# A change to a kernel

A Trainium2 kernel in Tile. Each change is traced through the code before it is run; then its result is given, and at the end why.

## The inputs

From the reference program:

~~~python
kernel_name = 'mk_recurrent_d1_jaxref_r8_1856e0'
~~~

The reference program's inputs, by name, type and shape:

~~~text
L0_attn_x: float32 [2, 1024, 512]
L0_attn_w_qkv: float32 [1536, 512]
L0_attn_b_qkv: float32 [1536]
L0_attn_w_out: float32 [512, 512]
L0_attn_b_out: float32 [512]
L0_ffn_w_gate: float32 [8, 170, 64]
L0_ffn_w_up: float32 [8, 170, 64]
L0_ffn_w_down: float32 [8, 64, 170]
~~~

## The kernel

This version passes the check below. Parts that the changes do not touch are left out, as marked.

~~~python
from contextlib import ExitStack
import numpy as np
import concourse.bass as bass
import concourse.tile as tile
from concourse import mybir
from concourse.masks import make_identity
from concourse._compat import with_exitstack
F32 = mybir.dt.float32
F32R = mybir.dt.float32r
BF16 = mybir.dt.bfloat16
AF = mybir.ActivationFunctionType
ALU = mybir.AluOpType
AX = mybir.AxisListType
PSUM = bass.MemoryType.PSUM
DRAM = bass.MemoryType.DRAM
P = 128
B, S, D = 2, 1024, 512
NT = B * S
H, HD = 32, 16
NG = H // 4
KD = D // P
C8, H8 = D // 8, 170
HID = 8 * H8
NM = (HID + P - 1) // P
EPS = 1e-5
BIG = 1e30
ROW_M, ROW_A = 16, 17
NR = 128
# ... lines 29 to 40 left out
    for (j, i, k), sign in s.items():
        assert (i, k) not in terms
# ... lines 43 to 45 left out
TERMS = octonion_terms()
@with_exitstack
def kernel_body(
# ... lines 49 to 55 left out
    bv: bass.AP,
    bo: bass.AP,
    wg: bass.AP,
    wu: bass.AP,
    wd: bass.AP,
    cmask: bass.AP,
    calibi: bass.AP,
    conehot: bass.AP,
    csel: bass.AP,
# ... lines 65 to 262 stand in the diff
    vp = ctx.enter_context(tc.tile_pool(name="vp", bufs=2))
# ... lines 264 to 276 stand in the diff
        for n in range(2):
            nc.sync.dma_start(
                out=t[:, n].rearrange("p k w h e -> p (k w h e)"), in_=wqk[2 * gp[1] + n]
            )
        wq_raw[gp] = t
    def compact_wq(gp):
        t = wq_raw.pop(gp)
        w = wqp.tile([P, KD, 2, P], F32, tag="wq", name=f"wq_{gp[0]}_{gp[1]}")
        for n in range(2):
            for k in range(KD):
                nc.gpsimd.tensor_copy(
                    w[:, k, :, n * 64 : (n + 1) * 64].rearrange("p w (h d) -> p w h d", d=HD),
# ... lines 289 to 298 stand in the diff
                out=bqk_sb[n * 64 + i * HD : n * 64 + (i + 1) * HD, :, :],
                in_=bqk[i * 32 : i * 32 + HD, :].rearrange(
# ... lines 301 to 314 stand in the diff
    nc.gpsimd.memset(mask16, 0.0)
    nc.gpsimd.affine_select(
        out=mask16,
        in_=mask16,
        pattern=[[1, P]],
        compare_op=ALU.is_ge,
        fill=-BIG,
# ... lines 322 to 344 stand in the diff
            if kt == 0 and c == 0:
                v = vp.tile([P, 8, 16 * VC + 16], F32, tag="v", name=f"v_{b}_{hh}")
                v_tiles[b, hh] = v
                nc.gpsimd.memset(v, 1.0)
            if c == 0:
                box[kt] = ps_m.tile([P, 512], F32, tag="m", name=f"pv_{b}_{hh}_{kt}")
            ps = box[kt]
            pe(
                nc.tensor.matmul(
                    ps[:, 0:256],
                    lhsT=xnT[:, c, b * S + kt * P : b * S + (kt + 1) * P],
                    rhs=wv_sb[:, c, hh * 256 : (hh + 1) * 256],
                    start=(c == 0),
                    stop=(c == KD - 1),
                )
            )
            if c == KD - 1:
                nc.vector.tensor_tensor(
                    v_tiles[b, hh][:, kt, 0 : 16 * VC].rearrange("p (h e) -> p h e", e=VC)[
                        :, :, 0:HD
                    ],
                    ps[:, 0:256].rearrange("p (h d) -> p h d", d=HD),
                    bv_sb[:, hh * 256 : (hh + 1) * 256].rearrange("p (h d) -> p h d", d=HD),
                    ALU.add,
                )
        return [
            (1024, lambda kt=kt, c=c: product(kt, c), "v" if c == KD - 1 else None)
            for kt in range(8)
            for c in range(KD)
        ]
    def qk_items(b, gp):
        box = {}
        def product(which, c, kt):
            if (which, c, kt) == (0, 0, 0):
                compact_wq((b, gp))
                parts[b, gp] = [
                    spill.tile([2, P, S], F32, tag=f"sp{w}", name=f"sp_{b}_{gp}_{w}")
                    for w in range(2)
                ]
                n = b * NP + gp + 1
                if n < B * NP:
                    load_wq((n // NP, n % NP))
            if kt == 0:
                box["ps"] = ps_m.tile([P, 512], F32, tag="m", name=f"pqk_{b}_{gp}_{which}_{c}")
            ps = box["ps"]
            pe(
                nc.tensor.matmul(
                    ps,
                    lhsT=wq_tiles[b, gp][:, kt, which, :],
                    rhs=xnT[:, kt, b * S + c * 512 : b * S + (c + 1) * 512],
                    start=(kt == 0),
                    stop=(kt == KD - 1),
                )
            )
            if kt < KD - 1:
                return
            bias = bqk_sb[:, which, gp : gp + 1]
            st = stg.tile([P, 2, 512], F32R, tag="st", name=f"st_{b}_{gp}_{which}_{c}")
            nc.scalar.activation(st[:, 0, :], ps, AF.Identity, bias=bias)
            nc.vector.scalar_tensor_tensor(
                st[:, 1, :], ps, bias, st[:, 0, :].bitcast(F32), ALU.add, ALU.subtract
            )
            nc.sync.dma_start(
                out=parts[b, gp][which][:, :, c * 512 : (c + 1) * 512].rearrange(
                    "l p n -> p l n"
                ),
                in_=st.bitcast(F32),
            )
        return [
            (2048, lambda w=w, c=c, kt=kt: product(w, c, kt), "qk" if kt == KD - 1 else None)
            for w in range(2)
            for c in range(2)
            for kt in range(KD)
        ]
    def heads(t, l, g, first, n):
        lo = (g % 2) * 64
        return t[l, lo : lo + 64, first : first + n].rearrange("(h d) n -> d h n", d=HD)
    def fill_k(b, g, half):
# ... lines 423 to 428 left out
        nc.sync.dma_start(
            out=k[64:66].bitcast(F32),
            in_=al_dram[:, 4 * g : 4 * g + 4, half * 512 : half * 512 + 512],
        )
    def fill_q(b, g, half):
        q = q_of(b, g, half)
        for r in range(4):
            nc.sync.dma_start(
                out=q[r * HD : (r + 1) * HD].bitcast(F32),
# ... lines 438 to 444 stand in the diff
                tiles["mx"] = wk.tile([P, 4, 4], F32, tag="mx", name=f"mx_{b}_{g}_{qc}")
                tiles["part"] = wk.tile([P, 16], F32, tag="part", name=f"mp_{b}_{g}_{qc}")
            t = 4 * qc + tl
            n = 512 if c < qc else (tl + 1) * P
            ps = ps_x.tile([P, 512], F32, tag="x", name=f"s1_{b}_{g}_{t}_{c}_{i}")
# ... lines 450 to 456 stand in the diff
                )
            )
            pm = tiles["part"][:, tl * 4 + i : tl * 4 + i + 1]
            if c < qc:
                nc.vector.tensor_reduce(pm, ps, AX.X, ALU.max)
                return
            scr = wk.tile([P, 512], F32, tag="scr", name=f"scr_{b}_{g}_{t}_{i}", bufs=1)
            nc.vector.tensor_tensor_reduce(
                out=scr[:, :n],
                in0=ps[:, :n],
                in1=mask[:, 512 - n : 512],
                scale=1.0,
# ... lines 469 to 485 left out
    def place_max(b, g, qc, tiles):
        q = q_of(b, g, qc)
        ps = ps_m.tile([P, 512], F32, tag="m", name=f"pm_{b}_{g}_{qc}")
        for tl in range(4):
            pe(
                nc.tensor.transpose(
                    ps[0:8, tl * P : (tl + 1) * P],
                    tiles["rm"][:, tl].rearrange("p h l -> p (h l)"),
                    ident,
                )
            )
# ... lines 497 to 503 stand in the diff
    p_tiles, po_tiles = {}, {}
    def width(qc, kt):
        return 512 - max(0, kt * P - qc * 512)
    def exp_step(b, g, qc, kt, i):
        q, k = q_of(b, g, qc), k_of(b, g, kt // 4)
        if i == 0:
            p_tiles[b, g, qc, kt] = pp.tile(
                [P, 4, 512], F32, tag="p", name=f"p_{b}_{g}_{qc}_{kt}"
            )
        w = width(qc, kt)
        ps = ps_e.tile([P, 512], F32, tag="e", name=f"s2_{b}_{g}_{qc}_{kt}_{i}")
# ... lines 515 to 526 left out
    def value_step(b, g, qc, kt):
        last = 4 * qc + 3
        if kt == 0:
            po_tiles[b, g, qc] = ps_o.tile([P, 512], F32, tag="po", name=f"po_{b}_{g}_{qc}")
        po = po_tiles[b, g, qc]
# ... lines 532 to 546 left out
            posb = wk.tile([P, 512], F32, tag="posb", name=f"posb_{b}_{g}_{qc}", bufs=1)
            nc.scalar.copy(posb, po)
            po_tiles[b, g, qc] = posb
    def normalise(b, g, qc):
        posb = po_tiles.pop((b, g, qc))
        o = op.tile([P, 4, 64], F32, tag="o", name=f"o_{b}_{g}_{qc}")
        pt = ps_m.tile([P, 4, 4, 32], F32, tag="m", name=f"pt_{b}_{g}_{qc}")
        for tl in range(4):
# ... lines 555 to 569 left out
        n = b * (S // P) + 4 * qc
        nc.sync.dma_start(
            out=att[n : n + 4, :, g * 64 : (g + 1) * 64].rearrange("t p n -> p t n"), in_=o
        )
    def out_items(b, qc):
        turned, fetched, box = {}, {}, {}
        def fetch(t):
            ot = wk.tile([P, D], F32, tag="ot", name=f"ot_{b}_{t}")
            nc.sync.dma_start(out=ot, in_=att[b * (S // P) + t])
# ... lines 579 to 584 stand in the diff
                    nc.tensor.transpose(
                        pt[:, c * P : (c + 1) * P],
                        ot[:, c * P : (c + 1) * P],
                        ident,
                    )
                )
            oT = wk.tile([P, KD, P], F32, tag="oT", name=f"oT_{b}_{t}")
            nc.scalar.copy(oT.rearrange("p c q -> p (c q)"), pt)
            turned[t] = oT
# ... lines 594 to 606 stand in the diff
                    lhsT=turned[t][:, c, :],
                    rhs=wo_sb[:, c, :],
                    start=(c == 0),
                    stop=(c == KD - 1),
                )
# ... lines 612 to 626 stand in the diff
            turn(t + 1)
# ... lines 628 to 641 stand in the diff
    exps = [(u, kt, i) for u in range(NU) for kt in range(4 * units[u][2] + 4) for i in range(4)]
    vals = [(u, kt) for u in range(NU) for kt in range(4 * units[u][2] + 4)]
    maxs, mtiles = [], []
    for u in range(NU):
        its, t = max_items(*units[u])
        mtiles.append(t)
        maxs += [(u, n, len(its), cost, emit) for n, (cost, emit) in enumerate(its)]
    size = [4 * (1280 + 2048 * qc) for _, _, qc in units]
    at = [sum(size[:u]) for u in range(NU + 1)]
# ... lines 651 to 657 stand in the diff
        for it in items:
            side.append((lo + (hi - lo) * done / total, ok, it))
            done += it[0]
# ... lines 661 to 695 stand in the diff
    for n in order:
        if n in seen:
            continue
        k = n
        while k > 0 and side[k - 1][2][2] is None:
            k -= 1
        while True:
            if k not in seen:
                seen.add(k)
                firsts.append(k)
            if side[k][2][2] is not None:
# ... lines 707 to 713 stand in the diff
    o_free = [0.0]
    p_ready, placed, fill_at = {}, {}, []
    link = [0.0]
    turns, norms = [], []
    HELD = 1e12
# ... lines 719 to 722 left out
    def run_act(t, cost):
        act[0] = max(act[0], t) + cost
        return act[0]
    def run_dve(t, cost):
        dve[0] = max(dve[0], t) + cost
        return dve[0]
    qk_done = []
    def try_fill():
# ... lines 731 to 744 stand in the diff
            pos = at[u] + sum(4 * width(units[u][2], k) for k in range(kt)) + i * width(
                units[u][2], kt
            )
        best = None
        def offer(ready, rank, go):
            nonlocal best
            start = max(ready, now[0])
            key = (start if start > now[0] + 60 else now[0], rank)
            if best is None or key < best[0]:
                best = (key, start, go)
        if turns:
            u, ready = turns[0]
            def go(u=u):
# ... lines 758 to 763 left out
        if norms:
            u, ready = norms[0]
            def go(u=u):
# ... lines 767 to 772 left out
        if V[0] < len(vals) and vals[V[0]] in p_ready:
            u, kt = vals[V[0]]
            def go(u=u, kt=kt):
# ... lines 776 to 778 left out
                if kt == 4 * units[u][2] + 3:
                    o_free[0] = run_act(now[0] + 100, 600)
                    norms.append((u, o_free[0] + 100))
# ... lines 782 to 784 left out
            offer(vready, 2, go)
        if S_[0] < len(side):
            due, ok, (cost, emit, kind) = side[S_[0]]
            if ok():
                def go(cost=cost, emit=emit, kind=kind):
# ... lines 790 to 795 stand in the diff
                        return
                    if kind == "v":
                        end = run_dve(now[0] + 100, 450)
                    elif kind == "qk":
                        end = run_dve(run_act(now[0] + 100, 700), 750)
                        done_qk[0] += 1
                        if done_qk[0] % 4 == 0:
                            qk_done.append(end + 4000)
                    elif kind == "t":
                        end = run_act(now[0] + 100, 600)
# ... lines 806 to 812 stand in the diff
            if fills[0] > 4 * g + 1 + 2 * units[u][2] and (n or u < 2 or u - 2 in placed):
                mpos = at[u] + (at[u + 1] - at[u]) * n / count
                def go(u=u, n=n, count=count, cost=cost, emit=emit):
                    emit()
                    M[0] += 1
                    now[0] += cost * 0.46
                    end = run_dve(now[0] + 100, cost * 1.1 + 190)
# ... lines 820 to 826 left out
        if E[0] < len(exps):
            u, kt, i = exps[E[0]]
            cell = E[0] // 4
            if u in placed and V[0] >= cell - 1:
                def go(u=u, kt=kt, i=i):
# ... lines 832 to 835 left out
                    now[0] += w * 0.46 + (100 if kt >= 4 * qc else 0)
                    end = run_act(now[0] + 100, w * 0.86 + 70)
                    take(e_free)[0] = end
# ... lines 839 to 847 stand in the diff
    pos = np.arange(1 - S, 1, dtype=np.float32)
    alibi = np.float32(4.0) * (slopes[:, None] * pos[None, :])
    onehot = np.zeros((H, NG, P), np.float32)
    for h in range(H):
        onehot[h, h // 4, 32 * (h % 4) + ROW_A] = 1.0
    mask = np.where(
# ... lines 854 to 866 left out
def _layout(i):
    a = {k: np.asarray(v) for k, v in i.items()}
    w, bias = a["L0_attn_w_qkv"], a["L0_attn_b_qkv"]
    wqk = np.zeros((NG, P, KD, 2, 4, 32), w.dtype)
# ... lines 871 to 888 left out
def kernel(**inputs):
# ... lines 890 to 893 left out
    for name, v in _layout(inputs).items():
        v = np.ascontiguousarray(v)
        arrays[f"in_{name}_dram"] = v
        args.append(
            nc.dram_tensor(
# ... lines 899 to 901 left out
    args.append(nc.dram_tensor("out_0_dram", (NT, D), F32, kind="ExternalOutput").ap())
# ... lines 903 to 906 left out
~~~

## The check

Each version is built for the chip and then run in the instruction-level simulator with its race detector on. The run must end, and the outputs must be finite and agree with the reference within bounds. A version can fail by a data race, a semaphore race, a deadlock, NaN or inf, wrong values, a read of memory that it has not written, or a refusal by the build. The simulator fills memory that was never written with NaN and refuses most reads of bytes that still belong to an earlier tile. Tile gives a tile its slot at its first write; tiles of one tag take their slots in the order in which the code first writes them, while other ready work may be reordered; a deadlock over slots is found when the kernel is built. The race detector takes semaphore waits and drains, with what follows from them, as order. Queue order serves between TensorE's matmuls and transposes, except in the row-tile case below; on another engine it does not order a compute instruction's write after an earlier compute instruction's read, whatever the distance. It also counts as data races, when nothing orders them, two engines on one PSUM bank and 32-partition quadrant, reads included; two matmuls from different row tiles of one tiling mode into one bank and quadrant; and two Pool instructions in which different Q7 cores both read or both write the same 16 partitions, the cores being counted from each operand's start partition. A wait on an engine's compute instruction covers its earlier compute instructions. Most reads of SBUF or PSUM bytes last written under another tensor's name are refused, padding included.

## Change 1, to the kernel above

~~~diff
--- before.py
+++ after.py
@@ -65,198 +65,12 @@
     out: bass.AP,
 ):
     nc = tc.nc
+    NP = NG // 2
+    VC = HD + 1
+    TT = NT // P
     const = ctx.enter_context(tc.tile_pool(name="const", bufs=1))
-    ident = const.tile([P, P], F32, name="ident")
-    make_identity(nc, ident)
-    eps = const.tile([P, 1], F32, name="eps")
-    nc.gpsimd.memset(eps, EPS)
-    xnT = const.tile([P, KD, NT], F32, name="xnT")
     dram = ctx.enter_context(tc.tile_pool(name="dram", bufs=1, space=DRAM))
-    gate = dram.tile([NT // P, P, D], F32, name="gate")
-    att = dram.tile([NT // P, P, D], F32, name="att")
-    with ExitStack() as ff:
-        wpool = ff.enter_context(tc.tile_pool(name="ffw", bufs=1))
-        mg = wpool.tile([P, KD, HID], F32R, name="mg")
-        mu = wpool.tile([P, KD, HID], F32R, name="mu")
-        md = wpool.tile([P, NM, D], F32R, name="md")
-        ones = wpool.tile([64, P], F32, name="ones")
-        nc.gpsimd.memset(ones, 1.0)
-        scale = {n: wpool.tile([P, 3], F32, name=f"sc_{n}") for n in "gud"}
-        copies = [0]
-        def signed_copy(dst, src, sign):
-            n = copies[0] % 4
-            copies[0] += 1
-            if n == 1:
-                nc.scalar.mul(dst, src, sign)
-            elif n == 3:
-                nc.gpsimd.tensor_scalar_mul(dst, src, sign)
-            else:
-                nc.vector.tensor_scalar_mul(dst, src, sign)
-        with tc.tile_pool(name="prep", bufs=2) as prep, tc.tile_pool(
-            name="xin", bufs=6
-        ) as xin, tc.tile_pool(name="nat", bufs=1) as natp, tc.tile_pool(
-            name="ps_tr", bufs=3, space=PSUM
-        ) as ps_tr, tc.tile_pool(name="ps_sum", bufs=2, space=PSUM) as ps_sum:
-            def load_weight(src, name):
-                w = prep.tile([P, HID], F32, tag="w", name=f"w_{name}", bufs=3)
-                nc.scalar.dma_start(out=w[0:64, :], in_=src)
-                nc.scalar.dma_start(out=w[64:128, :], in_=src)
-                return w
-            def ternary(w, name):
-                part = prep.tile([64, 1], F32, tag="part", name=f"part_{name}")
-                nc.vector.tensor_reduce(
-                    part, w[0:64, :], AX.X, ALU.add, apply_absolute_value=True
-                )
-                tot = ps_sum.tile([P, 1], F32, tag="tot", name=f"tot_{name}")
-                nc.tensor.matmul(tot, lhsT=ones, rhs=part, start=True, stop=True)
-                sc = scale[name]
-                n = 1.0 / (64 * HID)
-                nc.vector.tensor_scalar_mul(sc[:, 0:1], tot, n)
-                nc.vector.tensor_scalar_mul(sc[:, 1:2], sc[:, 0:1], 0.5)
-                nc.vector.tensor_scalar_mul(sc[:, 2:3], sc[:, 0:1], -0.5)
-                q = prep.tile([P, HID], F32, tag="q", name=f"q_{name}")
-                nc.vector.tensor_scalar(q, w, sc[:, 2:3], None, ALU.is_lt)
-                nc.vector.scalar_tensor_tensor(w, w, sc[:, 1:2], q, ALU.is_gt, ALU.subtract)
-            def expand_in(w, m):
-                for kt in range(KD):
-                    for k in range(8):
-                        for r in range(2):
-                            j, sign = TERMS[2 * kt + r, k]
-                            signed_copy(
-                                m[r * 64 : (r + 1) * 64, kt, k * H8 : (k + 1) * H8],
-                                w[r * 64 : (r + 1) * 64, j * H8 : (j + 1) * H8],
-                                sign,
-                            )
-            def expand_down(w):
-                nat = natp.tile([P, 4, HID], F32, name="nat")
-                for kp in range(4):
-                    for r in range(2):
-                        for i in range(8):
-                            j, sign = TERMS[i, 2 * kp + r]
-                            signed_copy(
-                                nat[r * 64 : (r + 1) * 64, kp, i * H8 : (i + 1) * H8],
-                                w[r * 64 : (r + 1) * 64, j * H8 : (j + 1) * H8],
-                                sign,
-                            )
-                for mt in range(NM):
-                    fs = min(P, HID - mt * P)
-                    pt = ps_tr.tile([P, 512], F32, tag="tr", name=f"ptd_{mt}")
-                    for kp in range(4):
-                        nc.tensor.transpose(
-                            pt[:fs, kp * P : (kp + 1) * P],
-                            nat[:, kp, mt * P : mt * P + fs],
-                            ident,
-                        )
-                    nc.scalar.copy(md[:fs, mt, :], pt[:fs, :])
-            def layer_norm(t):
-                xt = xin.tile([P, D], F32, tag="xt", name=f"xt_{t}")
-                nc.sync.dma_start(out=xt, in_=x[t * P : (t + 1) * P, :])
-                st = prep.tile([P, 6], F32, tag="st", name=f"st_{t}")
-                nc.vector.bn_stats(st, xt)
-                mv = prep.tile([P, 2], F32, tag="mv", name=f"mv_{t}")
-                nc.vector.bn_aggr(mv, st)
-                sd = prep.tile([P, 1], F32, tag="sd", name=f"sd_{t}")
-                nc.scalar.activation(sd, mv[:, 1:2], AF.Sqrt, bias=eps)
-                rs = prep.tile([P, 1], F32, tag="rs", name=f"rs_{t}")
-                nc.vector.reciprocal(rs, sd)
-                xn = xin.tile([P, D], F32, tag="xn", name=f"xn_{t}", bufs=3)
-                nc.vector.tensor_scalar(xn, xt, mv[:, 0:1], rs, ALU.subtract, ALU.mult)
-                pt = ps_tr.tile([P, KD, P], F32, tag="tr", name=f"ptx_{t}")
-                for c in range(KD):
-                    nc.tensor.transpose(pt[:, c, :], xn[:, c * P : (c + 1) * P], ident)
-                nc.scalar.copy(xnT[:, :, t * P : (t + 1) * P], pt)
-            al_dram = dram.tile([2, H, S], F32, name="al_dram")
-            al = natp.tile([H, S], F32, tag="al", name="al")
-            nc.scalar.dma_start(out=al, in_=calibi)
-            al2 = natp.tile([H, 2, S], F32R, tag="al2", name="al2")
-            nc.vector.tensor_copy(al2[:, 0, :], al)
-            nc.vector.tensor_tensor(al2[:, 1, :], al, al2[:, 0, :].bitcast(F32), ALU.subtract)
-            for n in range(2):
-                nc.sync.dma_start(out=al_dram[n], in_=al2[:, n, :].bitcast(F32))
-            wgt = load_weight(wg, "g")
-            wut = load_weight(wu, "u")
-            wdt = load_weight(wd, "d")
-            for t in range(4):
-                layer_norm(t)
-            ternary(wgt, "g")
-            ternary(wut, "u")
-            expand_in(wgt, mg)
-            expand_in(wut, mu)
-            for t in range(4, NT // P):
-                layer_norm(t)
-            ternary(wdt, "d")
-            expand_down(wdt)
-        with tc.tile_pool(name="xs", bufs=2) as xs, tc.tile_pool(
-            name="hid", bufs=3
-        ) as hid, tc.tile_pool(name="ps_g", bufs=2, space=PSUM) as ps_g, tc.tile_pool(
-            name="ps_u", bufs=2, space=PSUM
-        ) as ps_u, tc.tile_pool(name="ps_d", bufs=1, space=PSUM) as ps_d:
-            NB = NT // 512
-            halves, downs = {}, {}
-            def split(tb):
-                src = xnT[:, :, tb * 512 : (tb + 1) * 512]
-                xh = xs.tile([P, KD, 512], F32R, tag="xh", name=f"xh_{tb}")
-                xl = xs.tile([P, KD, 512], F32R, tag="xl", name=f"xl_{tb}")
-                nc.gpsimd.tensor_copy(xh, src)
-                nc.vector.tensor_tensor(xl, src, xh, ALU.subtract)
-                halves[tb] = (xh, xl)
-            def gate_up(tb, mt):
-                fs = min(P, HID - mt * P)
-                rows = slice(mt * P, mt * P + fs)
-                pg = ps_g.tile([P, 512], F32, tag="pg", name=f"pg_{tb}_{mt}")
-                pu = ps_u.tile([P, 512], F32, tag="pu", name=f"pu_{tb}_{mt}")
-                for ps, m in ((pg, mg), (pu, mu)):
-                    for kt in range(KD):
-                        for n, part in enumerate(halves[tb]):
-                            nc.tensor.matmul(
-                                ps[:fs, :],
-                                lhsT=m[:, kt, rows],
-                                rhs=part[:, kt, :],
-                                start=(kt == 0 and n == 0),
-                                stop=(kt == KD - 1 and n == 1),
-                            )
-                sg = hid.tile([P, 512], F32, tag="sg", name=f"sg_{tb}_{mt}")
-                nc.scalar.activation(sg[:fs, :], pg[:fs, :], AF.Silu, scale=scale["g"][:fs, 0:1])
-                h = hid.tile([P, 512], F32, tag="h", name=f"h_{tb}_{mt}")
-                nc.vector.scalar_tensor_tensor(
-                    h[:fs, :], pu[:fs, :], scale["u"][:fs, 0:1], sg[:fs, :], ALU.mult, ALU.mult
-                )
-                hh = hid.tile([P, 512], F32R, tag="hh", name=f"hh_{tb}_{mt}")
-                hl = hid.tile([P, 512], F32R, tag="hl", name=f"hl_{tb}_{mt}")
-                nc.scalar.copy(hh[:fs, :], h[:fs, :])
-                nc.gpsimd.tensor_tensor(hl[:fs, :], h[:fs, :], hh[:fs, :], ALU.subtract)
-                downs[tb, mt] = (hh, hl)
-            def down(tb, mt):
-                fs = min(P, HID - mt * P)
-                if mt == 0:
-                    downs[tb] = [
-                        ps_d.tile([P, 512], F32, tag=f"pd{st}", name=f"pd_{tb}_{st}")
-                        for st in range(4)
-                    ]
-                parts = downs.pop((tb, mt))
-                for st, pd in enumerate(downs[tb]):
-                    for n, part in enumerate(parts):
-                        nc.tensor.matmul(
-                            pd,
-                            lhsT=part[:fs, st * P : (st + 1) * P],
-                            rhs=md[:fs, mt, :],
-                            start=(mt == 0 and n == 0),
-                            stop=(mt == NM - 1 and n == 1),
-                        )
-                if mt == NM - 1:
-                    for st, pd in enumerate(downs[tb]):
-                        ga = hid.tile([P, 512], F32, tag="ga", name=f"ga_{tb}_{st}", bufs=2)
-                        nc.scalar.activation(ga, pd, AF.Silu, scale=scale["d"][:, 0:1])
-                        nc.sync.dma_start(out=gate[tb * 4 + st], in_=ga)
-            split(0)
-            work = [(tb, mt) for tb in range(NB) for mt in range(NM)]
-            for n, (tb, mt) in enumerate(work):
-                if mt == 4 and tb + 1 < NB:
-                    split(tb + 1)
-                gate_up(tb, mt)
-                if n:
-                    down(*work[n - 1])
-            down(*work[-1])
+    spill = ctx.enter_context(tc.tile_pool(name="spill", bufs=2, space=DRAM))
     aw = ctx.enter_context(tc.tile_pool(name="aw", bufs=1))
     wqp = ctx.enter_context(tc.tile_pool(name="wqp", bufs=1))
     stg = ctx.enter_context(tc.tile_pool(name="stg", bufs=2))
@@ -264,13 +78,21 @@
     pp = ctx.enter_context(tc.tile_pool(name="pp", bufs=2))
     op = ctx.enter_context(tc.tile_pool(name="op", bufs=2))
     wk = ctx.enter_context(tc.tile_pool(name="wk", bufs=2))
-    spill = ctx.enter_context(tc.tile_pool(name="spill", bufs=2, space=DRAM))
     ps_e = ctx.enter_context(tc.tile_pool(name="ps_e", bufs=3, space=PSUM))
     ps_x = ctx.enter_context(tc.tile_pool(name="ps_x", bufs=2, space=PSUM))
     ps_o = ctx.enter_context(tc.tile_pool(name="ps_o", bufs=1, space=PSUM))
     ps_m = ctx.enter_context(tc.tile_pool(name="ps_m", bufs=2, space=PSUM))
-    NP = NG // 2
-    VC = HD + 1
+    ident = const.tile([P, P], F32, name="ident")
+    make_identity(nc, ident)
+    eps = const.tile([P, 1], F32, name="eps")
+    nc.gpsimd.memset(eps, EPS)
+    ones = const.tile([64, P], F32, name="ones")
+    nc.gpsimd.memset(ones, 1.0)
+    xnT = const.tile([P, KD, NT], F32, name="xnT")
+    att = dram.tile([TT, P, D], F32, name="att")
+    proj = dram.tile([TT, P, D], F32, name="proj")
+    al_dram = dram.tile([2, H, S], F32, name="al_dram")
+    mw = dram.tile([NM, P, 12, P], F32, name="mw")
     wq_raw, wq_tiles = {}, {}
     def load_wq(gp):
         t = wqp.tile([P, 2, KD, 2, 4, 32], F32, tag="wqr", name=f"wqr_{gp[0]}_{gp[1]}")
@@ -289,10 +111,38 @@
                     t[:, n, k, :, :, 0:HD],
                 )
         wq_tiles[gp] = w
-    wv_sb = aw.tile([P, KD, D], F32, name="wv_sb")
-    nc.scalar.dma_start(out=wv_sb, in_=wv.rearrange("(k p) n -> p k n", p=P))
-    load_wq((0, 0))
+    q_ring, k_ring = [], []
+    def add_ring(pool, qs, ks):
+        for n in range(qs):
+            q = pool.tile([P, 4, 512], F32R, name=f"q_stack{len(q_ring)}")
+            nc.gpsimd.memset(q[64:128].bitcast(F32), 0.0)
+            nc.gpsimd.memset(q[64:66].bitcast(F32), 1.0)
+            q_ring.append(q)
+        for n in range(ks):
+            k = pool.tile([P, 4, 512], F32R, name=f"k_stack{len(k_ring)}")
+            nc.gpsimd.memset(k[64:128].bitcast(F32), -1.0)
+            k_ring.append(k)
+    wv_sb = wqp.tile([P, KD, D], F32, tag="wv", name="wv_sb")
     bqk_sb = aw.tile([P, 2, NP], F32, name="bqk_sb")
+    bv_sb = aw.tile([P, D], F32, name="bv_sb")
+    mask = aw.tile([P, 512], F32, name="mask")
+    bo_sb = aw.tile([P, D], F32, name="bo_sb")
+    wo_sb = aw.tile([P, KD, D], F32, name="wo_sb")
+    scale = {n: aw.tile([P, 3], F32, name=f"sc_{n}") for n in "gud"}
+    early = ctx.enter_context(tc.tile_pool(name="early", bufs=1))
+    head = ExitStack()
+    tmp = head.enter_context(tc.tile_pool(name="tmp", bufs=2))
+    x_tiles = {}
+    def load_x(t, eng):
+        xt = tmp.tile([P, D], F32, tag="xt", name=f"xt_{t}", bufs=4)
+        eng.dma_start(out=xt, in_=x[t * P : (t + 1) * P, :])
+        x_tiles[t] = xt
+    for t in range(4):
+        load_x(t, nc.sync)
+    wqr = wqp.tile([P, 2, KD, 2, 4, 32], F32, tag="wqr", name="wqr_0_0")
+    for n in range(2):
+        nc.scalar.dma_start(out=wqr[:, n].rearrange("p k w h e -> p (k w h e)"), in_=wqk[n])
+    wq_raw[0, 0] = wqr
     for n in range(2):
         for i in range(4):
             nc.scalar.dma_start(
@@ -301,14 +151,23 @@
                     "d (w g n) -> d w g n", w=2, n=2
                 )[:, :, :, n],
             )
-    bv_sb = aw.tile([P, D], F32, name="bv_sb")
-    nc.sync.dma_start(out=bv_sb, in_=bv.partition_broadcast(P))
-    mask = aw.tile([P, 512], F32, name="mask")
+    nc.scalar.dma_start(out=wv_sb, in_=wv.rearrange("(k p) n -> p k n", p=P))
+    nc.scalar.dma_start(out=bv_sb, in_=bv.partition_broadcast(P))
     nc.scalar.dma_start(out=mask, in_=cmask)
-    bo_sb = aw.tile([P, D], F32, name="bo_sb")
-    nc.sync.dma_start(out=bo_sb, in_=bo.partition_broadcast(P))
-    wo_sb = aw.tile([P, KD, D], F32, name="wo_sb")
-    nc.scalar.dma_start(out=wo_sb, in_=wo.rearrange("(k p) n -> p k n", p=P))
+    xn_tiles = {}
+    def normal(t):
+        xt = x_tiles.pop(t)
+        st = wk.tile([P, 6], F32, tag="lst", name=f"lst_{t}")
+        nc.vector.bn_stats(st, xt)
+        mv = wk.tile([P, 2], F32, tag="mv", name=f"mv_{t}")
+        nc.vector.bn_aggr(mv, st)
+        sd = wk.tile([P, 1], F32, tag="sd", name=f"sd_{t}")
+        nc.scalar.activation(sd, mv[:, 1:2], AF.Sqrt, bias=eps)
+        rs = wk.tile([P, 1], F32, tag="rs", name=f"rs_{t}")
+        nc.vector.reciprocal(rs, sd)
+        xn = tmp.tile([P, D], F32, tag="xn", name=f"xn_{t}")
+        nc.vector.tensor_scalar(xn, xt, mv[:, 0:1], rs, ALU.subtract, ALU.mult)
+        xn_tiles[t] = xn
     ident16 = aw.tile([P, P], BF16, name="ident16")
     make_identity(nc, ident16)
     mask16 = aw.tile([P, P], BF16, name="mask16")
@@ -322,23 +181,116 @@
         base=0,
         channel_multiplier=-1,
     )
-    q_ring, k_ring = [], []
-    for n in range(4):
-        q = aw.tile([P, 4, 512], F32R, name=f"q_stack{n}")
-        nc.gpsimd.memset(q[64:128].bitcast(F32), 0.0)
-        nc.gpsimd.memset(q[64:66].bitcast(F32), 1.0)
-        q_ring.append(q)
-    for n in range(5):
-        k = aw.tile([P, 4, 512], F32R, name=f"k_stack{n}")
-        nc.gpsimd.memset(k[64:128].bitcast(F32), -1.0)
-        k_ring.append(k)
+    def pe(ins):
+        return tc.keep_in_program_order(ins)
+    assert all(j == i ^ k for (i, k), (j, _) in TERMS.items())
+    sgn = {n: const.tile([P, 4, 8], F32, name=f"sgn_{n}") for n in "id"}
+    for n, term in (("i", lambda r, c: TERMS[r, c][1]), ("d", lambda r, c: TERMS[c, r][1])):
+        nc.gpsimd.memset(sgn[n], 1.0)
+        for row in range(8):
+            for col in range(8):
+                if term(row, col) < 0:
+                    lo = (row % 2) * 64
+                    nc.gpsimd.memset(sgn[n][lo : lo + 64, row // 2, col : col + 1], -1.0)
+    w_tiles = {}
+    def load_weight(src, name):
+        w = tmp.tile([P, 8, H8], F32, tag="w", name=f"w_{name}")
+        nc.scalar.dma_start(out=w[0:64].rearrange("p j o -> p (j o)"), in_=src)
+        pairs = src.rearrange("p (j s o) -> p j s o", s=2, o=H8)
+        swapped = w[64:128].rearrange("p (j s) o -> p j s o", s=2)
+        for n in range(2):
+            nc.scalar.dma_start(out=swapped[:, :, n, :], in_=pairs[:, :, 1 - n, :])
+        w_tiles[name] = w
+    def ternary_sum(name):
+        w = w_tiles[name][0:64].rearrange("p j o -> p (j o)")
+        part = wk.tile([64, 1], F32, tag="wsum", name=f"wsum_{name}")
+        nc.vector.tensor_reduce(part, w, AX.X, ALU.add, apply_absolute_value=True)
+        w_tiles[name, "sum"] = part
+    def ternary_total(name):
+        tot = ps_m.tile([P, 512], F32, tag="m", name=f"tot_{name}")
+        part = w_tiles.pop((name, "sum"))
+        pe(nc.tensor.matmul(tot[:, 0:1], lhsT=ones, rhs=part, start=True, stop=True))
+        sc = scale[name]
+        n = 1.0 / (64 * HID)
+        nc.vector.tensor_scalar_mul(sc[:, 0:1], tot[:, 0:1], n)
+        nc.vector.tensor_scalar_mul(sc[:, 1:2], sc[:, 0:1], 0.5)
+        nc.vector.tensor_scalar_mul(sc[:, 2:3], sc[:, 0:1], -0.5)
+    def ternary_signs(name):
+        w = w_tiles[name].rearrange("p j o -> p (j o)")
+        sc = scale[name]
+        q = tmp.tile([P, HID], F32, tag="q", name=f"q_{name}", bufs=1)
+        nc.vector.tensor_scalar(q, w, sc[:, 2:3], None, ALU.is_lt)
+        nc.vector.scalar_tensor_tensor(w, w, sc[:, 1:2], q, ALU.is_gt, ALU.subtract)
+    def expand(name, kt, dtype):
+        w = w_tiles[name]
+        signs = sgn["d" if name == "d" else "i"]
+        m = tmp.tile([P, 8, H8], dtype, tag="m", name=f"m_{name}_{kt}")
+        def blocks(t):
+            return t.rearrange("p (a b c) o -> p a b c o", a=2, b=2)
+        for a in range(2):
+            for b in range(2):
+                nc.gpsimd.tensor_tensor(
+                    blocks(m)[:, a, b],
+                    blocks(w)[:, a ^ (kt // 2), b ^ (kt % 2)],
+                    signs[:, kt, 4 * a + 2 * b : 4 * a + 2 * b + 2]
+                    .rearrange("p (c o) -> p c o", o=1)
+                    .to_broadcast([P, 2, H8]),
+                    ALU.mult,
+                )
+        return m
+    def expand_in(name, kt):
+        m = expand(name, kt, F32R).rearrange("p k o -> p (k o)").bitcast(F32)
+        slot = kt + (4 if name == "u" else 0)
+        full = HID // P
+        nc.sync.dma_start(
+            out=mw[0:full, :, slot, :].rearrange("m p n -> p m n"),
+            in_=m[:, 0 : full * P].rearrange("p (m n) -> p m n", n=P),
+        )
+        nc.sync.dma_start(out=mw[full, :, slot, 0 : HID - full * P], in_=m[:, full * P : HID])
+    downs_box = {}
+    def expand_down(kp):
+        downs_box["nat"] = expand("d", kp, F32)
+    def turn_down(kp, first):
+        nat = downs_box["nat"].rearrange("p k o -> p (k o)")
+        last = min(first + 4, NM)
+        pt = ps_m.tile([P, 4, P], F32, tag="m", name=f"ptd_{kp}_{first}")
+        for mt in range(first, last):
+            fs = min(P, HID - mt * P)
+            pe(nc.tensor.transpose(pt[:fs, mt - first, :], nat[:, mt * P : mt * P + fs], ident))
+        md = tmp.tile([P, 4, P], F32R, tag="md", name=f"md_{kp}_{first}")
+        full = min(last, HID // P) - first
+        nc.scalar.copy(md[:, 0:full, :], pt[:, 0:full, :])
+        nc.sync.dma_start(
+            out=mw[first : first + full, :, 8 + kp, :].rearrange("m p n -> p m n"),
+            in_=md[:, 0:full, :].bitcast(F32),
+        )
+        if last == NM:
+            fs = HID - (NM - 1) * P
+            nc.scalar.copy(md[:fs, full, :], pt[:fs, full, :])
+            nc.sync.dma_start(out=mw[NM - 1, 0:fs, 8 + kp, :], in_=md[:fs, full, :].bitcast(F32))
+    def alibi_parts():
+        al = tmp.tile([P, HID], F32, tag="q", name="al", bufs=1)[0:H, 0:S]
+        nc.scalar.dma_start(out=al, in_=calibi)
+        for n in range(2):
+            part = tmp.tile([P, 8, H8], F32R, tag="m", name=f"al_{n}")
+            part = part.rearrange("p k o -> p (k o)")[0:H, 0:S]
+            if n == 0:
+                nc.vector.tensor_copy(part, al)
+                high = part
+            else:
+                nc.vector.tensor_tensor(part, al, high.bitcast(F32), ALU.subtract)
+            nc.sync.dma_start(out=al_dram[n], in_=part.bitcast(F32))
+    def norm_item(t):
+        pt = ps_m.tile([P, KD, P], F32, tag="m", name=f"ptx_{t}")
+        xn = xn_tiles.pop(t)
+        for c in range(KD):
+            pe(nc.tensor.transpose(pt[:, c, :], xn[:, c * P : (c + 1) * P], ident))
+        nc.scalar.copy(xnT[:, :, t * P : (t + 1) * P], pt)
     def q_of(b, g, half):
         return q_ring[(2 * (b * NG + g) + half) % 4]
     def k_of(b, g, half):
         return k_ring[(2 * (b * NG + g) + half) % 5]
     v_tiles, parts = {}, {}
-    def pe(ins):
-        return tc.keep_in_program_order(ins)
     def v_items(b, hh):
         box = {}
         def product(kt, c):
@@ -438,7 +390,6 @@
                 in_=heads(parts[b, g // 2][0], r // 2, g, half * 512, 512),
             )
     def max_items(b, g, qc):
-        q = q_of(b, g, qc)
         tiles = {}
         def step(tl, i, c):
             if (tl, i, c) == (0, 0, 0):
@@ -450,7 +401,7 @@
             pe(
                 nc.tensor.matmul(
                     ps[:, :n],
-                    lhsT=q[0 : NR - 2, i, tl * P : (tl + 1) * P],
+                    lhsT=q_of(b, g, qc)[0 : NR - 2, i, tl * P : (tl + 1) * P],
                     rhs=k_of(b, g, c)[0 : NR - 2, i, :n],
                     start=True,
                     stop=True,
@@ -497,7 +448,7 @@
         mr = wk.tile([8, 512], F32R, tag="mr", name=f"mr_{b}_{g}_{qc}")
         nc.scalar.copy(mr, ps[0:8, :])
         for i in range(4):
-            nc.scalar.dma_start(
+            nc.gpsimd.dma_start(
                 out=q[NR - 2 : NR, i, :].bitcast(F32),
                 in_=mr[2 * i : 2 * i + 2, :].bitcast(F32),
             )
@@ -579,6 +530,7 @@
             fetched[t] = ot
         def turn(t):
             ot = fetched.pop(t)
+            turned_out[0] += 1
             pt = ps_m.tile([P, 512], F32, tag="m", name=f"pot_{b}_{t}")
             for c in range(KD):
                 pe(
@@ -594,13 +546,8 @@
         def product(t, c):
             n = b * (S // P) + t
             if c == 0:
-                xt = wk.tile([P, D], F32, tag="xr", name=f"xr_{n}", bufs=1)
-                nc.sync.dma_start(out=xt, in_=x[n * P : (n + 1) * P, :])
-                ga = wk.tile([P, D], F32, tag="ga", name=f"gi_{n}", bufs=1)
-                nc.sync.dma_start(out=ga, in_=gate[n])
-                ps = ps_m.tile([P, 512], F32, tag="m", name=f"pout_{n}")
-                box["now"] = (xt, ga, ps)
-            xt, ga, ps = box["now"]
+                box["now"] = ps_m.tile([P, 512], F32, tag="m", name=f"pout_{n}")
+            ps = box["now"]
             pe(
                 nc.tensor.matmul(
                     ps,
@@ -612,15 +559,12 @@
             )
             if c < KD - 1:
                 return
-            y = wk.tile([P, D], F32, tag="y", name=f"y_{n}", bufs=1)
+            y = wk.tile([P, D], F32, tag="y", name=f"y_{n}")
             nc.vector.tensor_tensor(y, ps, bo_sb, ALU.add)
-            nc.gpsimd.tensor_tensor(y, y, ga, ALU.mult)
-            nc.gpsimd.tensor_tensor(y, y, xt, ALU.add)
-            nc.sync.dma_start(out=out[n * P : (n + 1) * P, :], in_=y)
-        def begin(t):
-            fetch(t)
-            fetch(t + 1)
-            turn(t)
+            nc.sync.dma_start(out=proj[n], in_=y)
+        def first():
+            fetch(4 * qc)
+            fetch(4 * qc + 1)
         def go_on(t):
             if t % 4 < 2:
                 fetch(t + 2)
@@ -628,14 +572,14 @@
         items = []
         for t in range(4 * qc, 4 * qc + 4):
             if t % 4 == 0:
-                items.append((512, lambda t=t: begin(t), "t"))
+                items.append((512, lambda t=t: turn(t), "t"))
             if t % 4 < 3:
                 items.append((512, lambda t=t: go_on(t), "t"))
             for c in range(KD):
                 items.append(
                     (2048, lambda t=t, c=c: product(t, c), "out" if c == KD - 1 else None)
                 )
-        return items
+        return items, first
     units = [(b, g, qc) for b in range(B) for g in range(NG) for qc in range(2)]
     units[-2:] = units[:-3:-1]
     NU = len(units)
@@ -651,7 +595,7 @@
     at += [at[-1] + size[0], at[-1] + 2 * size[0]]
     side = []
     def add(items, first, last, ok):
-        first, last = max(first, -2), max(last, -1.7)
+        first, last = max(first, -1), max(last, -1)
         lo, hi = (at[u] if u >= 0 else int(u * size[1]) for u in (first, last))
         total = sum(it[0] for it in items)
         done = 0
@@ -661,35 +605,41 @@
     E, V, M = [0], [0], [0]
     stored = {}
     fills = [0]
+    fetches, fetched, last_outs = {}, {}, []
+    turned_out = [0]
     def unit_of(lst, n):
         return lst[n][0] if n < len(lst) else NU
     for b in range(B):
         for hh in range(2):
             n = 2 * b + hh
             u = 8 * n
+            if n == 0:
+                continue
             add(
                 v_items(b, hh),
                 max(u - 7, -1),
                 u - 1,
                 lambda n=n: n < 2 or unit_of(vals, V[0]) >= 8 * (n - 1),
             )
-        for gp in range(NP):
+        for gp in range(1 - b, NP) if b == 0 else range(NP):
             n = b * NP + gp
             u = 4 * n
             add(
                 qk_items(b, gp),
-                u - 6 if n > 1 else n - 2,
-                u - 3 if n else -1.7,
+                u - 6 if n > 1 else -1,
+                u - 3,
                 lambda n=n: n < 2 or fills[0] >= 4 * (2 * n - 2),
             )
         for n, qc in enumerate((0, 1) if b + 1 < B else (1, 0)):
             u = (b + 1) * 2 * NG + n
             first, last = (u - 1, u) if b + 1 == B else (u + 3 + 4 * n, u + 9 + 4 * n)
+            its, fetch = out_items(b, qc)
+            fetches[b, NG - 1, qc] = fetch
             add(
-                out_items(b, qc),
+                its if (b, n) != (B - 1, 1) else last_outs.extend(its) or [],
                 first,
                 last,
-                lambda k=(b, NG - 1, qc): k in stored and stored[k] <= now[0],
+                lambda k=(b, NG - 1, qc): k in fetched and fetched[k] <= now[0],
             )
     order = sorted(range(len(side)), key=lambda n: side[n][0])
     firsts, seen = [], set()
@@ -707,7 +657,61 @@
                 break
             k += 1
     side = [side[n] for n in firsts]
+    lead_in = []
+    def quick(emit):
+        lead_in.append((-1, None, (0, emit, "none")))
+    def tokens(ts, load):
+        for t in ts:
+            if load:
+                quick(lambda t=t: load_x(t, nc.sync))
+        for t in ts:
+            quick(lambda t=t: normal(t))
+            lead_in.append((-1, None, (512, lambda t=t: norm_item(t), "t")))
+    qk = qk_items(0, 0)
+    vs = v_items(0, 0)
+    later = []
+    def put(items):
+        lead_in.extend((-1, None, it) for it in items)
+    tokens(range(4), False)
+    quick(lambda: [load_x(t, nc.sync) for t in range(4, 8)])
+    put(qk[0:4] + qk[8:12])
+    quick(alibi_parts)
+    tokens(range(4, 8), False)
+    put(qk[4:8] + qk[12:16])
+    quick(lambda: load_weight(wg, "g"))
+    quick(lambda: load_weight(wu, "u"))
+    put(vs[0:16])
+    quick(lambda: ternary_sum("g"))
+    put(vs[16:24])
+    lead_in.append((-1, None, (128, lambda: ternary_total("g"), "none")))
+    quick(lambda: ternary_signs("g"))
+    for kt in range(KD):
+        quick(lambda kt=kt: expand_in("g", kt))
+    put(vs[24:32])
+    quick(lambda: nc.scalar.dma_start(out=bo_sb, in_=bo.partition_broadcast(P)))
+    quick(lambda: nc.scalar.dma_start(out=wo_sb, in_=wo.rearrange("(k p) n -> p k n", p=P)))
+    tokens(range(8, 12), True)
+    quick(lambda: ternary_sum("u"))
+    lead_in.append((-1, None, (128, lambda: ternary_total("u"), "none")))
+    quick(lambda: ternary_signs("u"))
+    for kt in range(KD):
+        quick(lambda kt=kt: expand_in("u", kt))
+    quick(lambda: load_weight(wd, "d"))
+    tokens(range(12, 16), True)
+    quick(lambda: ternary_sum("d"))
+    lead_in.append((-1, None, (128, lambda: ternary_total("d"), "none")))
+    quick(lambda: ternary_signs("d"))
+    for kp in range(4):
+        quick(lambda kp=kp: expand_down(kp))
+        for first in range(0, NM, 4):
+            lead_in.append((-1, None, (512, lambda kp=kp, f=first: turn_down(kp, f), "t")))
+    def end_head():
+        head.close()
+        add_ring(ctx.enter_context(tc.tile_pool(name="late", bufs=1)), 2, 3)
+    quick(end_head)
+    side = [(d, ok or (lambda: True), it) for d, ok, it in lead_in + side]
     done_qk = [0]
+    add_ring(early, 2, 2)
     now = [0.0]
     act, dve = [0.0], [0.0]
     e_free, x_free, m_free = [0.0] * 3, [0.0] * 2, [0.0] * 2
@@ -731,14 +735,24 @@
         n, part = divmod(fills[0], 4)
         if n >= B * NG or len(qk_done) <= n // 2:
             return
+        if n == 1 and len(q_ring) < 4 or part == 2 and len(k_ring) < 2:
+            return
         if unit_of(exps, E[0]) < 2 * (n - 2) + (0, 1, 2, 2)[part]:
             return
         (fill_q if part % 2 else fill_k)(n // NG, n % NG, part // 2)
         fills[0] += 1
         link[0] = max(now[0], link[0], qk_done[n // 2]) + 4500
         fill_at.append(link[0] + 2500)
+    def try_fetch():
+        for n, k in enumerate(fetches):
+            if k in fetched or k not in stored or stored[k] > now[0]:
+                continue
+            if turned_out[0] == 4 * n:
+                fetches[k]()
+                fetched[k] = now[0] + 6000
     while E[0] < len(exps) or V[0] < len(vals) or S_[0] < len(side) or norms:
         try_fill()
+        try_fetch()
         pos = at[NU + 1]
         if E[0] < len(exps):
             u, kt, i = exps[E[0]]
@@ -790,6 +804,8 @@
                     emit()
                     S_[0] += 1
                     now[0] += cost * 0.45
+                    if kind == "none":
+                        return
                     if HELD not in m_free:
                         take(m_free)[0] = HELD
                     if kind is None:
@@ -806,7 +822,8 @@
                     else:
                         end = run_dve(now[0] + 100, 700)
                     m_free[m_free.index(HELD)] = end
-                offer(0 if HELD in m_free else min(m_free), 3 if pos >= due else 6, go)
+                ready = 0 if HELD in m_free or not cost else min(m_free)
+                offer(ready, 3 if pos >= due else 6, go)
         if M[0] < len(maxs):
             u, n, count, cost, emit = maxs[M[0]]
             g = u // 2
@@ -839,9 +856,128 @@
                     if i == 3:
                         p_ready[u, kt] = end
                 offer(max(placed[u] if kt == 0 else 0, min(e_free)), 5, go)
-        assert best is not None
+        if best is None:
+            now[0] += 500
+            assert now[0] < 1e8
+            continue
         now[0] = max(now[0], best[1])
         best[2]()
+    wpool = [
+        wqp.tile([P, 12, P], F32R, tag="wqr", name="fw_0"),
+        vp.tile([P, 12, P], F32R, tag="v", name="fw_1"),
+        wqp.tile([P, 12, P], F32R, tag="wv", name="fw_2"),
+        k_ring[2],
+        k_ring[3],
+        k_ring[4],
+        q_ring[3],
+        k_ring[1],
+        q_ring[2],
+        k_ring[0],
+        vp.tile([P, 12, P], F32R, tag="v", name="fw_10"),
+    ]
+    fw = []
+    for mt in range(NM):
+        t = wpool[mt]
+        if 2 < mt < 10:
+            t = t.rearrange("p h n -> p (h n)")[:, 0 : 12 * P]
+            t = t.rearrange("p (s n) -> p s n", n=P)
+        fw.append(t)
+    halves, downs = {}, {}
+    def split(tb):
+        src = xnT[:, :, tb * 512 : (tb + 1) * 512]
+        if tb % 2 == 0:
+            xh, xl = q_ring[0], q_ring[1]
+        else:
+            xh, xl = (
+                pp.tile([P, KD, 512], F32R, tag="p", name=f"{n}_{tb}") for n in ("xh", "xl")
+            )
+        nc.gpsimd.tensor_copy(xh, src)
+        nc.vector.tensor_tensor(xl, src, xh, ALU.subtract)
+        halves[tb] = (xh, xl)
+    def load_fw(mt):
+        fs = min(P, HID - mt * P)
+        nc.sync.dma_start(out=fw[mt][:, 0:8, 0:fs].bitcast(F32), in_=mw[mt, :, 0:8, 0:fs])
+        nc.sync.dma_start(out=fw[mt][:fs, 8:12, :].bitcast(F32), in_=mw[mt, 0:fs, 8:12, :])
+    def gate_up(tb, mt):
+        fs = min(P, HID - mt * P)
+        pg = ps_x.tile([P, 512], F32, tag="x", name=f"pg_{tb}_{mt}")
+        pu = ps_x.tile([P, 512], F32, tag="x", name=f"pu_{tb}_{mt}")
+        for n0, ps in ((0, pg), (4, pu)):
+            for kt in range(KD):
+                for n, part in enumerate(halves[tb]):
+                    pe(
+                        nc.tensor.matmul(
+                            ps[:fs, :],
+                            lhsT=fw[mt][:, n0 + kt, 0:fs],
+                            rhs=part[:, kt, :],
+                            start=(kt == 0 and n == 0),
+                            stop=(kt == KD - 1 and n == 1),
+                        )
+                    )
+        sg = wk.tile([P, 512], F32, tag="oT", name=f"sg_{tb}_{mt}")
+        nc.scalar.activation(sg[:fs, :], pg[:fs, :], AF.Silu, scale=scale["g"][:fs, 0:1])
+        h = wk.tile([P, 512], F32, tag="y", name=f"h_{tb}_{mt}")
+        nc.vector.scalar_tensor_tensor(
+            h[:fs, :], pu[:fs, :], scale["u"][:fs, 0:1], sg[:fs, :], ALU.mult, ALU.mult
+        )
+        hs = stg.tile([P, 2, 512], F32R, tag="st", name=f"hs_{tb}_{mt}")
+        nc.scalar.copy(hs[:fs, 0, :], h[:fs, :])
+        nc.gpsimd.tensor_tensor(hs[:fs, 1, :], h[:fs, :], hs[:fs, 0, :], ALU.subtract)
+        downs[tb, mt] = hs
+    def down(tb, mt):
+        fs = min(P, HID - mt * P)
+        if mt == 0:
+            downs[tb] = [
+                (ps_o if st == 3 else ps_e).tile(
+                    [P, 512], F32, tag="po" if st == 3 else "e", name=f"pd_{tb}_{st}"
+                )
+                for st in range(4)
+            ]
+        hs = downs.pop((tb, mt))
+        for st, pd in enumerate(downs[tb]):
+            for n in range(2):
+                pe(
+                    nc.tensor.matmul(
+                        pd,
+                        lhsT=hs[:fs, n, st * P : (st + 1) * P],
+                        rhs=fw[mt][:fs, 8:12, :].rearrange("p s n -> p (s n)"),
+                        start=(mt == 0 and n == 0),
+                        stop=(mt == NM - 1 and n == 1),
+                    )
+                )
+        if mt < NM - 1:
+            return
+        for st, pd in enumerate(downs[tb]):
+            n = tb * 4 + st
+            s = wk.tile([P, D], F32, tag="scr", name=f"s_{n}", bufs=1)
+            nc.sync.dma_start(out=s, in_=proj[n])
+            xt = wk.tile([P, D], F32, tag="posb", name=f"xr_{n}", bufs=1)
+            nc.sync.dma_start(out=xt, in_=x[n * P : (n + 1) * P, :])
+            ga = wk.tile([P, D], F32, tag="mr", name=f"ga_{n}")
+            nc.scalar.activation(ga, pd, AF.Silu, scale=scale["d"][:, 0:1])
+            y = wk.tile([P, D], F32, tag="y", name=f"y2_{n}")
+            nc.vector.tensor_tensor(y, ga, s, ALU.mult)
+            nc.gpsimd.tensor_tensor(y, y, xt, ALU.add)
+            nc.sync.dma_start(out=out[n * P : (n + 1) * P, :], in_=y)
+    split(0)
+    for mt in range(NM):
+        load_fw(mt)
+    work = [(tb, mt) for tb in range(NT // 512) for mt in range(NM)]
+    for n, (tb, mt) in enumerate(work):
+        if mt == 4 and tb + 1 < NT // 512:
+            split(tb + 1)
+        gate_up(tb, mt)
+        if n:
+            down(*work[n - 1])
+        if n == 1 and (B - 1, NG - 1, 0) not in fetched:
+            fetches[B - 1, NG - 1, 0]()
+        if n >= 2:
+            while last_outs:
+                _, emit, kind = last_outs.pop(0)
+                emit()
+                if kind == "out":
+                    break
+    down(*work[-1])
 def _constants():
     m = np.arange(1, H + 1, dtype=np.float32) * np.float32(8 / H)
     slopes = (np.float32(1.0) / np.power(np.float32(2.0), m)).astype(np.float32)
~~~

### Trace

1. Hunks in order.
- Head hunk: the FF prologue (`mg`, `mu`, `md`, `gate`, pools `ffw`/`prep`/`hid`) goes; `spill` moves up.
- Setup hunks: `ident`, `eps`, `ones`, `xnT`, `att`, `proj`, `al_dram`, `mw` are made; `add_ring` splits the q/k rings over `early` and `late`; `tmp` hangs on `head`; x and weight DMAs move.
- Helpers: `normal`, `sgn`, `load_weight`, `ternary_*`, `expand*`, `turn_down`, `alibi_parts`, `norm_item`.
- `max_items`: `q_of` is called late. `place_max`: DMA moves to gpsimd.
- `out_items`: writes `proj`, returns `first`. Side list: `lead_in`, `try_fetch`, kind "none", idle step instead of assert.
- Tail: FF after attention, with weights in wqr/v/wv slots and the ring stacks, PSUM tags x, e, po.

2. Does SBUF fit while `tmp` is open? Bytes per partition, small tiles rounded to 32.
- const: 512+32+512+32768+128+128 = 34080.
- aw: 32+3·2048+8192+96+512 = 14976.
- wqp: 8192+4096+8192 = 20480. stg 8192. vp 2·9216 = 18432. pp 16384. op 2048.
- wk: mx 128, part 128, scr 2048, posb 2048, mr, ot, oT and y 4096 each, `rm` about 256, LN and wsum tiles 320: 21312.
- early: 4·8192 = 32768.
- tmp: xt 8192, xn 4096, w 10880, q 5440, m 10880, md 4096 = 43584.
Sum: 212256, against 208 KiB = 212992 if the Trainium skill's figure for usable SBUF (224 less a 16 KiB scratch) is exact. That leaves 736 bytes. Lines 469-485 and 555-569, where small `wk` tiles may be made, are left out; a few 64-byte tiles fit. `late` is 5·8192 = 40960, less than the `tmp` it replaces. PSUM is 3+2+1+2 = 8 banks. The sum closes narrowly, with the unseen small tiles as residue.

3. Does `expand` give the old matrix? Old: row 2kt+r, column k takes block j = (2kt+r)^k, asserted by `j == i ^ k`. The upper 64 partitions hold swapped pairs (`pairs[:, :, 1 - n, :]`), so slot 2kt^k there holds block (2kt^k)^1. `blocks(w)[:, a ^ (kt // 2), b ^ (kt % 2)]` is exactly index 2kt^k. Signs: `sgn["i"][lo.., row//2, col]` with row 2kt+r. For down, `TERMS[c, r]` with column i and row 2kp+r matches the old `TERMS[i, 2 * kp + r]`. The broadcast is [P,2,1] to [P,2,170], equal to the output block. Values agree.

4. `sgn` memsets: a full memset on partitions 0-127 is followed by `sgn[n][lo : lo + 64, ...]` at lo = 64. Cores are counted from the start, so cores 0-3 now write partitions that cores 4-7 wrote. Is this unordered? The bytes overlap, so the access history has a WAW edge, and `expand` has a RAW edge to the memsets. Tile emits a wait whenever the required tick is ahead of the engine's observed tick, and all semaphores are its task; the Trainium skill's GPSIMD page demands such a wait where a Pool instruction reads partitions that a different core wrote in the preceding Pool instruction. With that wait it is ordered. The residue is whether Tile omits same-engine waits for Pool, which no printed line suggests.

5. `mw` coverage. `expand_in` writes m-tiles 0..9 whole, and tile 10 at columns 0:80, slots 0-7. `turn_down`: first 0 and 4 write four tiles each; first 8 has full = 2, writing tiles 8 and 9, then `mw[10, 0:80, 8+kp, :]`. `load_fw(10)` reads `[:, 0:8, 0:80]` and `[0:80, 8:12, :]`: all written. The matmuls read `0:fs` and `:fs` of `fw`, the parts just loaded. The ring views take 1536 of 2048 elements of the same named tensor. The F32R sides of the DMAs are bitcast to F32, so no cast falls on HWDGE.

6. `tmp` slots. xt has 4: loads 4-7 follow `normal(0..3)`; 8-11 and 12-15 likewise. xn has 2, consumed by the next item. w has 2: `load_weight(wd)` comes after `expand_in("g")` has used w_g. q has 1: al, then q_g, q_u, q_d, each finished before the next. m has 2: al_0 and al_1 are live together, and fit. `head.close()` is the last lead-in item, after all 16 tokens and all `turn_down` calls, and late tiles wait on the releases. No cycle.

7. Are ring entries used before they exist? `add_ring(early, 2, 2)` runs before the loop. Group n = 0 uses q0, q1, k0, k1. Group 1 needs q2, q3, k2, k3; `if n == 1 and len(q_ring) < 4 ... return` holds all its fills until `end_head`, and groups go in order. `max_items` no longer indexes the empty ring when it is built. Closed.

8. Could a value step run before v? `qk_done` adds 4000 and `link` 4500, then 16 max steps and placing follow. After the last qk item, v tiles 0-3 take 16·1024·0.45 ≈ 7.4 µs at rank 3, and all 32 about 15 µs. Unit 0 needs only kt 0-3 and unit 1 comes much later. Quick items cost 0 and do not stall the list. `al_dram` is written by `alibi_parts` ahead of `qk[4:8]`, hence before any `fill_k`. Accumulation groups are cut at multiples of four, so no other side item splits one.

9. Fetch and exit. Keys are in order (0,7,0), (0,7,1), (1,7,1), (1,7,0); `turned_out[0] == 4 * n` counts one first turn plus three from `go_on`. The third set stays in `side`, so the loop cannot end before it; the fourth is fetched there or at `n == 1`. `add([])` divides nothing. When nothing is ready, the clock steps 500.

10. Tail slots. hs has 2: hs_n needs down(n-2), emitted at trip n-1. Ring halves: tb 0 uses q0/q1, tb 1 the two p slots, tb 2 q0/q1 again at (1,4), after the tb 0 matmuls; weights use q2, q3 and k0-k4, disjoint. pd takes three e slots and po. The oT tag mixes sg with oT: after t0, one oT stays live and the other slot is freed by product t0, then passes to sg and back. Should a copy wait for the live oT, the product that frees it needs no later copy, so PE advances. Tag y holds h, y and y2, all short-lived; ot has two, each freed by its turn.

11. Is `proj` written before it is read? Tokens 8-11 come from `last_outs`, one per trip at n = 2..5; down(2,10) reads them at n = 33. Tokens 0-7 and 12-15 are written in the loop. `ga*s + xt` equals the old order of product and residual. The DMA operands on `nc.gpsimd` in `place_max` are SBUF and same dtype, legal there. The gpsimd operands in `split`, hs and y are all SBUF.

12. Weighing. Nothing followed to a failure. The riskiest new accesses are the `sgn` sub-memsets at partition 64, closed against the full memset of their own tile by Tile's tick waits on overlapping bytes, and the late rings over `tmp`, closed by `quick(end_head)` being last with the n = 1 fills held. Space is the main doubt at 736 bytes, then a Pool race. The forecast is a pass.

Verdict before the run: it passes the check (chance of passing: 77 in 100).

### Result

The version passed the check.

## Why change 1 passed

A near version deadlocked:

~~~text
DeadlockException: Deadlock detected!
Tile ot_0_2_6047 (needed by I-6048, InstDMACopy from kernel.py::529) is waiting for a slot of tag 'ot' of pool 'wk' (bufs=2); all of that tag's slots are held by ot_0_4_5371, ot_0_5_5373.
Tile fw_1_9364 (needed by I-9370, InstDMACopy from kernel.py::898) is waiting for a slot of tag 'v' of pool 'vp' (bufs=2); all of that tag's slots are held by v_1_0_3294, v_1_1_5404.
If the tiles on a line above must be live at the same time, raise bufs= for their tag or give some of them another tag.
  line 1038, in kernel: with tile.TileContext(nc) as tc:
~~~

From that version to this one:

~~~diff
--- before.py
+++ after.py
@@ -123,5 +123,5 @@
             nc.gpsimd.memset(k[64:128].bitcast(F32), -1.0)
             k_ring.append(k)
-    wv_sb = aw.tile([P, KD, D], F32, name="wv_sb")
+    wv_sb = wqp.tile([P, KD, D], F32, tag="wv", name="wv_sb")
     bqk_sb = aw.tile([P, 2, NP], F32, name="bqk_sb")
     bv_sb = aw.tile([P, D], F32, name="bv_sb")
@@ -531,4 +531,5 @@
         def turn(t):
             ot = fetched.pop(t)
+            turned_out[0] += 1
             pt = ps_m.tile([P, 512], F32, tag="m", name=f"pot_{b}_{t}")
             for c in range(KD):
@@ -606,4 +607,5 @@
     fills = [0]
     fetches, fetched, last_outs = {}, {}, []
+    turned_out = [0]
     def unit_of(lst, n):
         return lst[n][0] if n < len(lst) else NU
@@ -743,6 +745,8 @@
         fill_at.append(link[0] + 2500)
     def try_fetch():
-        for k in fetches:
-            if k not in fetched and k in stored and stored[k] <= now[0]:
+        for n, k in enumerate(fetches):
+            if k in fetched or k not in stored or stored[k] > now[0]:
+                continue
+            if turned_out[0] == 4 * n:
                 fetches[k]()
                 fetched[k] = now[0] + 6000
@@ -862,5 +866,5 @@
         wqp.tile([P, 12, P], F32R, tag="wqr", name="fw_0"),
         vp.tile([P, 12, P], F32R, tag="v", name="fw_1"),
-        wv_sb,
+        wqp.tile([P, 12, P], F32R, tag="wv", name="fw_2"),
         k_ring[2],
         k_ring[3],
@@ -875,8 +879,5 @@
     for mt in range(NM):
         t = wpool[mt]
-        if mt == 2:
-            t = t.rearrange("p k n -> p (k n)")[:, 0 : 12 * P].bitcast(F32R)
-            t = t.rearrange("p (s n) -> p s n", n=P)
-        elif 2 < mt < 10:
+        if 2 < mt < 10:
             t = t.rearrange("p h n -> p (h n)")[:, 0 : 12 * P]
             t = t.rearrange("p (s n) -> p s n", n=P)
@@ -916,5 +917,5 @@
         sg = wk.tile([P, 512], F32, tag="oT", name=f"sg_{tb}_{mt}")
         nc.scalar.activation(sg[:fs, :], pg[:fs, :], AF.Silu, scale=scale["g"][:fs, 0:1])
-        h = wk.tile([P, 512], F32, tag="ot", name=f"h_{tb}_{mt}")
+        h = wk.tile([P, 512], F32, tag="y", name=f"h_{tb}_{mt}")
         nc.vector.scalar_tensor_tensor(
             h[:fs, :], pu[:fs, :], scale["u"][:fs, 0:1], sg[:fs, :], ALU.mult, ALU.mult
~~~

The place most easily broken is the early fetch of the attention rows. Tag `ot` of `wk` has two slots. `first` fills both with rows 4·qc and 4·qc+1. `go_on` then fetches t+2 once `turn(t)` has been written, and each `turn` frees one slot.

In the near version `try_fetch` issued a block as soon as `stored[k] <= now[0]`. Block (0,7,1) therefore wrote `ot_0_4` and `ot_0_5` while block (0,7,0) still had rows 2 and 3 to fetch. The message shows this: `ot_0_2` waits for slots held by `ot_0_4` and `ot_0_5`. Their turns come after `turn(2)` in `side`, and `pe` keeps TensorE in program order, so neither slot is ever freed. The `fw_1` wait on the `v` slots is likely downstream: later value steps that read `v_1_0` and `v_1_1` would stand behind the same turn.

In this version `turned_out[0] == 4 * n` holds block n back until all four turns of every earlier block are written, so slots are requested in the order in which they are freed. The rule, from the check's text and the message, is that tiles of one tag are first written in code order and a cycle is refused at build.

On a chip. No chip run of this version is shown, and a pass in the simulator leaves that open.

The trace in hindsight. The forecast was right. Step 9 came nearest: it quoted `turned_out[0] == 4 * n` and counted one turn plus three, which is correct. Step 10 noted that `ot` has two slots. Neither asked what an early fetch of a later block does to them, and step 12 named the `sgn` memsets and the late rings as riskiest instead.

The build settles the doubt over small tiles in left-out lines. The race detector raised nothing on step 4's Pool memsets, which settles it for the simulator only. Step 8 rested on estimated times.

To carry over. When a fetch moves ahead of the work list that consumes it, check that a later block cannot take the tag's slots while an earlier block still has tiles of that tag to write.
